# A change to a kernel

A Trainium2 kernel in raw Bass. Each change is traced through the code before it is run; then its result is given, and at the end why.

## The inputs

From the reference program:

~~~python
kernel_name = 'mk_perceiver_d2_seqx_r4_a83f61'
~~~

The reference program's inputs, by name, type and shape:

~~~text
x: float32 [16, 64, 256]
ctx_1024: float32 [16, 1601, 256]
mask_B_ik0: int32 [16]
mask_Bx1xSxS2_fk0: float32 [16, 1, 64, 1601]
L0_xattn_Wq: float32 [256, 256]
L0_xattn_Wk: float32 [256, 256]
L0_xattn_Wv: float32 [256, 256]
L0_xattn_Wo: float32 [256, 256]
L0_attn_time_decay: float32 [256]
L0_attn_time_first: float32 [256]
L0_attn_Wk_t: float32 [256, 256]
L0_attn_Wv_t: float32 [256, 256]
L0_attn_Wr_t: float32 [256, 256]
L0_attn_Wk_c: float32 [1024, 256]
L0_attn_Wv_c: float32 [256, 1024]
L0_attn_Wr_c: float32 [256, 256]
L0_attn_ln1_g: float32 [256]
L0_attn_ln1_b: float32 [256]
L0_attn_ln2_g: float32 [256]
L0_attn_ln2_b: float32 [256]
L0_attn_mix_k: float32 [256]
L0_attn_mix_v: float32 [256]
L0_attn_mix_r: float32 [256]
L0_attn_cmix_k: float32 [256]
L0_attn_cmix_r: float32 [256]
L0_ffn_Wr: float32 [256, 8]
L0_ffn_W1: float32 [8, 256, 1024]
L0_ffn_b1: float32 [8, 1024]
L0_ffn_W2: float32 [8, 1024, 256]
L0_ffn_b2: float32 [8, 256]
L1_xattn_Wq: float32 [256, 256]
L1_xattn_bq: float32 [256]
L1_xattn_Wk: float32 [256, 256]
L1_xattn_bk: float32 [256]
L1_xattn_Wv: float32 [256, 256]
L1_xattn_bv: float32 [256]
L1_xattn_Wo: float32 [256, 256]
L1_xattn_bo: float32 [256]
L1_attn_Wq: float32 [256, 256]
L1_attn_Wk: float32 [256, 128]
L1_attn_Wv: float32 [256, 128]
L1_attn_Wo: float32 [256, 256]
L1_attn_lambda_q1: float32 [8]
L1_attn_lambda_k1: float32 [8]
L1_attn_lambda_q2: float32 [8]
L1_attn_lambda_k2: float32 [8]
L1_attn_rms_w: float32 [16]
L1_ffn_w_router: float32 [256]
L1_ffn_w_block: float32 [256, 256]
~~~

## The kernel

This version passes the check below. Parts that the changes do not touch are left out, as marked.

~~~python
from contextlib import ExitStack
import numpy as np
import concourse.bass as bass
from concourse import mybir
F32 = mybir.dt.float32
F32R = mybir.dt.float32r
ACT = mybir.ActivationFunctionType
ALU = mybir.AluOpType
AX = mybir.AxisListType
P = 128
NB, T, D, KEYS = 16, 64, 256, 1601
TOK = NB * T
NT = TOK // P
HALVES = D // P
BANK = 512
PAIRS = 8
# ... lines 17 to 21 left out
CONST = {}
def shape_constants():
    r = np.arange(P)
    parts = []
    def put(name, a):
        a = np.asarray(a, np.float32)
        full = np.zeros((P, a.shape[1]), np.float32)
        full[:a.shape[0]] = a
        CONST[name] = (sum(x.shape[1] for x in parts), a.shape[1])
        parts.append(full)
    put("ident", np.eye(P))
    put("one", np.ones((P, 1)))
    put("max_rows", [[float(x >= 96 and (x - 96) // 4 == j) for j in range(4)] for x in r])
    put("sum_rows0", [[float(x == c // 32 * 32 + 16) for c in range(P)] for x in r])
    put("sum_rows1", [[float(x == c // 32 * 32) for c in range(P)] for x in r])
    put("head_of_pair", [[float(x % 32 // 16 == hh) for hh in range(2)] for x in r])
    put("same_query", [[float(x % T == c % T) for c in range(P)] for x in r])
    put("same_sequence", [[float(x // T == c // T) for c in range(P)] for x in r])
    put("own_column", [[float(x % T == c) for c in range(T)] for x in r])
    put("earlier_column", [[float(c < x % T) for c in range(T)] for x in r])
# ... lines 42 to 48 stand in the diff
    cos, sin = np.cos(freqs).astype(np.float32), np.sin(freqs).astype(np.float32)
    put("cos", np.stack([cos[:, x % 4] for x in r]))
    put("sin", np.stack([sin[:, x % 4] if x % 8 < 4 else -sin[:, x % 4] for x in r]))
    return np.concatenate(parts, axis=1)
CONSTANTS = shape_constants()
class Chip:
    def __init__(self, nc):
        self.nc, self.used = nc, []
    def sem(self, name):
        self.used.append(self.nc.alloc_semaphore(name))
        return self.used[-1]
    def end_stage(self):
        self.nc.clear_and_free_semaphores(self.used)
        self.nc.all_engine_barrier()
        self.used = []
def after(eng, sem, count):
    if not isinstance(count, int) or count > 0:
        eng.wait_ge(sem, count)
def counted(eng, sem):
    at = [0]
    def link(ins):
        at[0] += 1
        ins.then_inc(sem, 1)
        eng.wait_ge(sem, at[0])
# ... lines 73 to 87 left out
def norm_stage(nc, chip, x, y, yT, weights, affine=None, twice=False, more_sync=None, more_pool=None, tag=""):
    with ExitStack() as ctx:
        def sb(name, shape, dt=F32):
            return ctx.enter_context(nc.sbuf_tensor(name + tag, shape, dt))
        def sem(name):
            return chip.sem(name + tag)
# ... lines 94 to 96 left out
        ps = [ctx.enter_context(nc.psum_tensor(f"tr{i}{tag}", [P, BANK], F32)) for i in range(4)]
        chain, var_ready, std_ready, y_ready = (
            sem("norm_" + n) for n in ("chain", "var_ready", "std_ready", "y_ready"))
        turned, loaded = sem("norm_turned"), sem("norm_loaded")
# ... lines 101 to 133 left out
        def _(act):
# ... lines 135 to 139 left out
            for q in range(2):
                for h in range(HALVES):
                    act.wait_ge(turned, 2 * q + h + 1)
# ... lines 143 to 145 left out
                    else:
                        nc.scalar.activation(yT(h, q), src.rearrange("p (b t) -> p b t", t=T), ACT.Identity,
                                             scale=affine[0][:, h:h + 1], bias=affine[1][:, h:h + 1])
        @block.tensor
        def _(pe):
            for q in range(2):
                for n in range(4 * q, 4 * q + 4):
                    pe.wait_ge(y_ready, n + 1)
                    for h in range(HALVES):
                        ins = nc.tensor.transpose(ps[2 * q + h][:, P * (n % 4):P * (n % 4) + P],
                                                  z[:, n, P * h:P * h + P], chip.ident)
                        if n % 4 == 3:
                            ins.then_inc(turned, 1)
def chan(w):
    return w.rearrange("(c p) n -> p c n", p=P)
def query_stage(nc, chip, cross, yT, wq, bq, scale, qT, tag):
    with ExitStack() as ctx:
        ps = [ctx.enter_context(nc.psum_tensor(f"q{i}{tag}", [P, BANK], F32)) for i in range(4)]
# ... lines 164 to 193 left out
class Cross:
    def __init__(self, nc, chip, ctx, ctxT, tag):
        def sb(name, shape, dt=F32):
            return ctx.enter_context(nc.sbuf_tensor(name + tag, shape, dt))
# ... lines 198 to 206 left out
        at = 4 * m + j
# ... lines 208 to 212 left out
    def split(self, pool, m, j):
# ... lines 214 to 217 left out
        self.nc.gpsimd.tensor_tensor(self.xl[:, :, cols], self.raw[j % 2][:, :, 0:w],
                                     self.xh[:, :, cols].bitcast(F32), ALU.subtract).then_inc(self.ctx_ready, 1)
# ... lines 220 to 248 left out
def cross_attention(nc, chip, cross, qT, attnT, wk, wv, bk, bv, mask, late, late_in, tag):
# ... lines 250 to 255 left out
    with ExitStack() as ctx:
        def sb(name, shape, dt=F32):
            return ctx.enter_context(nc.sbuf_tensor(name + tag, shape, dt))
        def sem(name):
            return chip.sem(name + tag)
# ... lines 261 to 264 left out
        qs = [sb(f"q_stack{i}", [P, PAIRS, P], F32R) for i in range(2)]
        turn, high = sb("neg_max_cols", [P, PW]), sb("neg_max_hi", [P, 4], F32R)
        parts = sb("max_parts", [P, 4, 4])
        kept, rec, own0 = sb("out_copy", [P, P]), sb("rec", [P, P]), sb("own0", [P, T])
# ... lines 269 to 273 left out
        ST = [ctx.enter_context(nc.psum_tensor(f"scoresT{i}{tag}", [P, BANK], F32)) for i in range(2)]
        PJ = [ctx.enter_context(nc.psum_tensor(f"project{i}{tag}", [P, BANK], F32)) for i in range(2)]
        OUT = ctx.enter_context(nc.psum_tensor("values" + tag, [P, HALVES, P], F32))
# ... lines 277 to 282 left out
        scored, score_free, max_step, max_ready = sem("scored"), sem("score_free"), sem("max_step"), sem("max_ready")
        scoredT, exp_done, values_done, out_kept = sem("scoredT"), sem("exp_done"), sem("values_done"), sem("out_kept")
# ... lines 285 to 288 left out
        def rows(tile):
# ... lines 290 to 292 left out
        def wait_kept(eng, unit):
            eng.wait_ge(project_free[PROJECTION[unit] % 2], PROJECTION[unit] // 2 + 1)
        @block.sync
        def _(sp):
# ... lines 297 to 345 left out
            sp.wait_ge(ctx_ready, 4 * NB)
# ... lines 347 to 349 left out
        def _(pool):
# ... lines 351 to 355 left out
            def split_queries(m):
# ... lines 357 to 359 left out
                nc.gpsimd.tensor_tensor(qhl[:, 1, :, :], now, qhl[:, 0, :, :].bitcast(F32),
                                        ALU.subtract).then_inc(q_split, 1)
            def spread_queries(m):
# ... lines 363 to 365 left out
                nc.gpsimd.tensor_tensor(
# ... lines 367 to 369 left out
                    .to_broadcast([96, PAIRS, 2, T]), ALU.mult).then_inc(q_ready, 1)
                pool.wait_ge(q_ready, m + 1)
            def masks(m):
# ... lines 373 to 378 left out
                nc.gpsimd.tensor_tensor(out[T:P, 0:KEYS], raw[T:P, :], out[T:P, 0:KEYS].bitcast(F32),
                                        ALU.subtract).then_inc(mask_ready, 1)
# ... lines 381 to 396 left out
        def _(pe):
            def wait_bank(unit):
                after(pe, project_free[PROJECTION[unit] % 2], PROJECTION[unit] // 2)
            def k_unit(m, k):
                chunk, h, bank = k % 4, k // 4, bank_of(("k", m, k))
# ... lines 402 to 408 left out
            def v_unit(m, u):
                bank = bank_of(("v", m, u))
# ... lines 411 to 443 left out
            def scoresT(g, t):
                at, r, m, h = KT * g + t, rows(t), g // 2, g % 2
                bank, cols = ST[at % 2], slice(P * t, P * t + rows(t))
# ... lines 447 to 455 left out
                for j in range(4):
                    ins = nc.tensor.matmul(bank[0:r, P * j:P * j + P], stack[h][:, j, cols],
                                           qs[m % 2][:, 4 * h + j, :], start=not masked, stop=True,
                                           skip_group_check=masked)
                ins.then_inc(scoredT, 1)
            def values(g, t):
                at, r, m, h = KT * g + t, rows(t), g // 2, g % 2
                if t == 0:
                    after(pe, out_kept, g)
                if h == 0 and t % 2 == 0:
                    wait_kept(pe, ("v", m, t // 2))
                pe.wait_ge(exp_done, at + 1)
                for a in range(2):
                    for j in range(4):
                        ins = nc.tensor.matmul(OUT[PW * j:PW * j + PW, h, T * a:T * a + T],
                                               v[m % 2][0:r, PAIRS * t + 4 * h + j, 16 * a:16 * a + PW],
                                               eT[at % RING][0:r, P * j + T * a:P * j + T * a + T],
                                               start=t == 0 and a == 0, stop=t == KT - 1, skip_group_check=True)
                ins.then_inc(values_done, 1)
# ... lines 475 to 560 left out
            def largest(g, k):
                chunk, j, m, at = k // 4, k % 4, g // 2, SCORE["score", g, k]
                w = cross.width(chunk)
                if masked and k == 0 and g % 2 == 0:
                    dve.wait_ge(mask_step, 2 * m + 1)
                dve.wait_ge(scored, at + 1)
                if masked:
                    nc.vector.tensor_tensor_reduce(
                        SC[at % 3][:, 0:w], SC[at % 3][:, 0:w], mf[m % 2][:, BANK * chunk:BANK * chunk + w], 1.0, NEG,
                        ALU.add, ALU.max, parts[:, j, chunk:chunk + 1]).then_inc(score_free, 1)
                else:
                    nc.vector.reduce_max(parts[:, j, chunk:chunk + 1], SC[at % 3][:, 0:w], AX.X).then_inc(score_free, 1)
# ... lines 573 to 627 left out
def output_stage(nc, chip, attnT, wo, bo_row, late_in, loads, tag):
    with ExitStack() as ctx:
        ps = [ctx.enter_context(nc.psum_tensor(f"o{i}{tag}", [P, BANK], F32)) for i in range(4)]
        done, ones_set = chip.sem("o_done" + tag), chip.sem("ones" + tag)
        ones = ctx.enter_context(nc.sbuf_tensor("ones" + tag, [1, P], F32))
        block = ctx.enter_context(nc.Block())
        @block.tensor
        def _(pe):
            pe.wait_ge(ones_set, 1)
            if late_in is not None:
                pe.wait_ge(late_in, 16 * loads)
            for n in range(NT):
                out = ps[n // 2][:, D * (n % 2):D * (n % 2) + D]
                for c in range(HALVES):
                    ins = nc.tensor.matmul(out, attnT[:, c, P * n:P * n + P], wo[:, c, :], start=c == 0,
                                           stop=c == 1 and bo_row is None)
                if bo_row is not None:
                    ins = nc.tensor.matmul(out, ones[:, :], bo_row, start=False, stop=True)
                if n % 2:
                    ins.then_inc(done, 1)
        @block.vector
        def _(dve):
            nc.vector.memset(ones[:, :], 1.0).then_inc(ones_set, 1)
            for q in range(NT // 2):
                dve.wait_ge(done, q + 1)
                nc.vector.tensor_tensor(chip.x[:, 2 * q:2 * q + 2, :],
                                        chip.x[:, 2 * q:2 * q + 2, :],
                                        ps[q][:, :].rearrange("p (a c) -> p a c", c=D), ALU.add)
# ... lines 656 to 659 left out
        def sb(name, shape, dt=F32):
            return ctx.enter_context(nc.sbuf_tensor(name + tag, shape, dt))
        y, shifted = sb("y", [P, NT, D]), sb("shifted", [P, HALVES, NB, T + 1])
# ... lines 663 to 677 left out
        norm_stage(nc, chip, chip.x, y, target, weights, affine=(cols["ln1_g"], cols["ln1_b"]), twice=True, tag=tag)
# ... lines 679 to 684 left out
        now, before = shifted[:, h, :, 1:T + 1], shifted[:, h, :, 0:T]
# ... lines 686 to 688 left out
def time_mix(nc, chip, y, shifted, mixes, first, wt, tag):
    EPS = 1e-8
    with ExitStack() as ctx:
        def sb(name, shape, dt=F32):
            return ctx.enter_context(nc.sbuf_tensor(name + tag, shape, dt))
        def sem(name):
            return chip.sem(name + tag)
        rest = sb("rest", [P, 5, HALVES])
        mixed, part = [sb(f"mixed{i}", [P, HALVES, TOK]) for i in range(3)], sb("part", [P, NB, T])
# ... lines 698 to 702 left out
        ps = [ctx.enter_context(nc.psum_tensor(f"tm{i}{tag}", [P, BANK], F32)) for i in range(8)]
        chain, mixed_ready, projected, kept = sem("chain"), sem("mixed_ready"), sem("projected"), sem("kept")
# ... lines 705 to 769 left out
        def _(pe):
            for i, n in enumerate(("Wk_t", "Wv_t", "Wr_t")):
                pe.wait_ge(mixed_ready, i + 1)
                for h in range(HALVES):
                    for q in range(2):
                        bank = 4 * (i % 2) + 2 * h + q
# ... lines 776 to 805 left out
def channel_mix(nc, chip, y, shifted, mixes, wrc, wkc, wvc, tag):
    FC = wvc.shape[1]
    with ExitStack() as ctx:
        def sb(name, shape, dt=F32):
            return ctx.enter_context(nc.sbuf_tensor(name + tag, shape, dt))
        def sem(name):
            return chip.sem(name + tag)
        rest, part = sb("crest", [P, 5, HALVES]), sb("cpart", [P, NB, T])
# ... lines 814 to 817 left out
        chain, mixed_ready, up, relu, squared = (sem("cchain"), sem("cmixed_ready"), sem("up"), sem("relu"),
                                                 sem("squared"))
# ... lines 820 to 874 left out
        def _(pool):
            for u in range(2 * FC):
                pool.wait_ge(relu, u + 1)
                t = hidden[:, u % FC, BANK * (u // FC):BANK * (u // FC) + BANK]
                nc.gpsimd.tensor_tensor(t, t, t, ALU.mult).then_inc(squared, 1)
# ... lines 880 to 882 left out
def dispatch_tables():
    r = np.arange(P)
    parts = []
    def put(name, a):
        a = np.asarray(a, np.float32) * np.ones((P, 1), np.float32)
        TABLE[name] = (sum(x.shape[1] for x in parts), a.shape[1])
        parts.append(a)
# ... lines 890 to 900 left out
def experts_stage(nc, chip, dram, tag):
    w1_d, w2_d, b1_d = dram["L0_ffn_W1"], dram["L0_ffn_W2"], dram["L0_ffn_b1"]
    with ExitStack() as ctx:
        def sb(name, shape, dt=F32):
            return ctx.enter_context(nc.sbuf_tensor(name + tag, shape, dt))
        def sem(name):
            return chip.sem(name + tag)
        y, yT, wr = sb("y", [P, NT, D]), sb("yT", [P, HALVES, TOK]), sb("wr", [P, HALVES, E])
# ... lines 909 to 919 left out
def dispatched_experts(nc, chip, y, yT, wr, tables, b1, b2, w1_d, w2, w2_in, tag):
    CHUNKS, RING = 4, 3
    with ExitStack() as ctx:
        def sb(name, shape, dt=F32):
            return ctx.enter_context(nc.sbuf_tensor(name + tag, shape, dt))
        def sem(name):
            return chip.sem(name + tag)
# ... lines 927 to 942 left out
        comb = [ctx.enter_context(nc.psum_tensor(f"comb{i}{tag}", [P, BANK], F32)) for i in range(4)]
        chain, hi_done, y_split = sem("chain"), sem("hi_done"), sem("y_split")
        logits_done, shifted, exps, key_ready, counted_all = (
            sem(n) for n in ("logits_done", "shifted", "exps", "key_ready", "counted_all"))
# ... lines 947 to 958 left out
        def wide(t, n):
            return t.rearrange("p (n o) -> p n o", o=1).to_broadcast([P, t.shape[1], n])
        def rows(t, n):
# ... lines 962 to 975 left out
        def _(pool):
            nc.gpsimd.tensor_copy(yh[:, :, :], y[:, :, :]).then_inc(hi_done, 1)
            pool.wait_ge(hi_done, 1)
            nc.gpsimd.tensor_tensor(yl[:, :, :], y[:, :, :], yh[:, :, :].bitcast(F32), ALU.subtract).then_inc(y_split, 1)
        @block.tensor
        def _(pe):
            def dispatch(k):
                w = places(k)
                for piece in range(2):
# ... lines 985 to 987 left out
                    for c in range(HALVES):
                        for i in range(NT // 2):
                            n, bank = NT // 2 * piece + i, comb[2 * (k % 2) + c]
# ... lines 991 to 1018 left out
            def combine(s):
                pe.wait_ge(permT_ready, s + 1)
                pe.wait_ge(o_ready, s + 1)
                for n in range(NT):
                    bank = comb[n // 2][:, D * (n % 2):D * (n % 2) + D]
                    nc.tensor.matmul(bank, permT[s % 2][:, P * n:P * n + P], o[s % 2][0][:, :], start=False, stop=False,
                                     skip_group_check=True)
# ... lines 1026 to 1037 left out
            for n in range(NT):
                left = NT - n
                ins = nc.tensor.matmul(counts3[:, n + 1:NT + 1, :], table("ones"),
                                       key[:, n:n + 1, :].to_broadcast([P, left, E]), start=False, stop=n == NT - 1,
                                       skip_group_check=True)
# ... lines 1043 to 1074 left out
        def _(act):
            def keep_sorted(k):
                for c in range(HALVES):
                    act.wait_ge(sorted_done, 2 * k + c + 1)
                    nc.scalar.activation(ysT[:, c, BANK * k:BANK * k + places(k)], comb[2 * (k % 2) + c][:, 0:places(k)],
                                         ACT.Copy).then_inc(sorted_kept, 1)
            def gelu(s):
                for f in range(FC):
# ... lines 1083 to 1086 left out
                    nc.scalar.activation(g[s % 2][:, f, :], hid[f // 4][:, P * (f % 4):P * (f % 4) + P], ACT.Gelu,
                                         bias=b1_slot[:, s, f:f + 1]).then_inc(gelu_done, 1)
            def keep_hi(s):
                act.wait_ge(down_done, s + 1)
                after(act, combined, s - 1)
                nc.scalar.activation(o[s % 2][0][:, :], out[:, :], ACT.Copy).then_inc(o_hi_done, 1)
            act.wait_ge(shifted, 1)
            nc.scalar.activation(lg[:, :, :], lg[:, :, :], ACT.Exp).then_inc(exps, 1)
            act.wait_ge(key_turned, 1)
            for i in range(2):
                nc.scalar.activation(keyT[:, 4 * i:4 * i + 4, :], hid[i][0:E, :].rearrange("p (n c) -> p n c", c=P),
                                     ACT.Copy).then_inc(key_kept, 1)
# ... lines 1099 to 1101 left out
            for i in range(2):
                nc.scalar.activation(posT[:, BANK * i:BANK * i + BANK], hid[i][:, :], ACT.Copy).then_inc(pos_kept, 1)
# ... lines 1104 to 1112 left out
        def _(dve):
# ... lines 1114 to 1126 left out
            def keep_lo(s):
                dve.wait_ge(o_hi_done, s + 1)
                nc.vector.tensor_tensor(o[s % 2][1][:, :], out[:, :], o[s % 2][0][:, :].bitcast(F32),
                                        ALU.subtract).then_inc(o_ready, 1)
# ... lines 1131 to 1133 left out
            nc.vector.tensor_tensor(lg[:, :, :], lg[:, :, :], wide(top[:, :], E), ALU.subtract).then_inc(shifted, 1)
# ... lines 1135 to 1140 left out
            nc.vector.tensor_tensor(key[:, :, :], key[:, :, :], wide(best[:, :], E), ALU.is_equal).then_inc(key_ready, 1)
# ... lines 1142 to 1162 left out
            nc.vector.tensor_tensor(diag[:, :, :], rows(chip.ident, NT), wide(pos[:, :], P), ALU.mult).then_inc(diag_ready, 1)
# ... lines 1164 to 1166 left out
            link(nc.vector.tensor_tensor(
                b1_wide[:, :, :].rearrange("p s (f e) -> p s f e", e=E),
                upto[:, :, :].rearrange("p s (f e) -> p s f e", f=1).to_broadcast([P, SLOTS, FC, E]),
                b1[:, :, :].rearrange("p e (s f) -> p s f e", s=1).to_broadcast([P, SLOTS, FC, E]), ALU.mult))
            nc.vector.tensor_reduce(b1_slot[:, :, :].rearrange("p s f -> p (s f)"),
                                    b1_wide[:, :, :].rearrange("p s (f e) -> p (s f) e", e=E), AX.X,
# ... lines 1173 to 1180 left out
                dve.wait_ge(combined, SLOTS + n // 2 * 2 + 1)
                nc.vector.scalar_tensor_tensor(chip.x[:, n, :], comb[n // 2][:, D * (n % 2):D * (n % 2) + D],
                                               pmax[:, n:n + 1], chip.x[:, n, :], ALU.mult, ALU.add)
def differential_stage(nc, chip, dram, tag):
    U, S, KV, HD = 16, T, 8, 8
    LAMBDA_INIT = 0.8 - 0.6 * float(np.exp(-0.3 * 12))
    with ExitStack() as ctx:
        def sb(name, shape, dt=F32):
            return ctx.enter_context(nc.sbuf_tensor(name + tag, shape, dt))
        def sem(name):
            return chip.sem(name + tag)
        yT, wo = sb("yT", [P, HALVES, TOK]), sb("wo", [P, HALVES, D])
        wq, wk, wv = sb("wq", [P, HALVES, 2 * D]), sb("wk", [P, HALVES, D]), sb("wv", [P, HALVES, P])
        lam, gain = sb("lam", [P, 4, HD]), sb("gain", [P, 2 * HD])
        with nc.sbuf_tensor("y" + tag, [P, NT, D], F32) as y:
            def all_rows(a):
                return a.rearrange("(o d) -> o d", o=1).to_broadcast([P, a.shape[0]])
            weights = [(wq[:, :, :], chan(dram["dWq"])), (wk[:, :, :], chan(dram["dWk"])),
                       (wv[:, :, :], chan(dram["L1_attn_Wv"])), (wo[:, :, :], chan(dram["dWo"])),
                       (gain[:, :], all_rows(dram["L1_attn_rms_w"]))]
# ... lines 1201 to 1209 stand in the diff
            lp, ls = [c2.enter_context(nc.sbuf_tensor(n + tag, s, F32)) for n, s in
                      (("lp", [P, 2, HD]), ("ls", [P, 4]))]
            pj = [c2.enter_context(nc.psum_tensor(f"dj{i}{tag}", [P, BANK], F32)) for i in range(8)]
            chain, projected, rotated, v_done, lam_in, lam_out, doubled = [
                chip.sem(n + tag) for n in ("dchain", "dprojected", "rotated", "dv_done",
                                                                  "lam_in", "lam_out", "doubled")]
            block = c2.enter_context(nc.Block())
            @block.gpsimd
            def _(pool):
                for c in range(HALVES):
# ... lines 1220 to 1236 stand in the diff
                for b in range(NB):
                    if b % 4 == 0:
                        pe.wait_ge(rotated, 3 + b // 8)
                    for c in range(HALVES):
                        ins = nc.tensor.matmul(pj[4 + b // 4][:, P * (b % 4):P * (b % 4) + P],
                                               twice[:, c, b, :, :].rearrange("p a t -> p (a t)"),
                                               wv[:, c, :], start=c == 0, stop=c == 1)
                    if b % 4 == 3:
                        ins.then_inc(v_done, 1)
            @block.vector
            def _(dve):
                link = counted(dve, chain)
# ... lines 1249 to 1454 stand in the diff
        def sb(name, shape, dt=F32):
            return ctx.enter_context(nc.sbuf_tensor(name + tag, shape, dt))
        def sem(name):
            return chip.sem(name + tag)
        y, yT, w, wr = sb("y", [P, NT, D]), sb("yT", [P, HALVES, TOK]), sb("w", [P, HALVES, D]), sb("wr", [P, D])
        norm_stage(nc, chip, chip.x, y, lambda h, q: yT[:, h, BANK * q:BANK * q + BANK],
                   [(w[:, :, :], chan(dram["L1_ffn_w_block"])),
                    (wr[:, :], dram["L1_ffn_w_router"].rearrange("(o d) -> o d", o=1).to_broadcast([P, D]))], tag=tag)
        prod, out = sb("prod", [P, NT, D]), sb("gelu", [P, NT, D])
        score, mine, rank, rest = [sb(n, [P, NT]) for n in ("score", "mine", "rank", "rest")]
        own, others, above, equal = [sb(n, [P, NT, T]) for n in ("own", "others", "above", "equal")]
        pr = ctx.enter_context(nc.psum_tensor("pr" + tag, [P, BANK], F32))
        pm = [ctx.enter_context(nc.psum_tensor(f"pm{i}{tag}", [P, BANK], F32)) for i in range(4)]
        chain, own_ready, spread, projected, gelus = [sem(n) for n in ("fchain", "own_ready", "spread", "fprojected",
                                                                       "gelus")]
        block = ctx.enter_context(nc.Block())
        def wide(t, n):
            return t[:, :].rearrange("p (n o) -> p n o", o=1).to_broadcast([P, NT, n])
        def table(name):
            return chip.cst(name).rearrange("p (o t) -> p o t", o=1).to_broadcast([P, NT, T])
        @block.tensor
        def _(pe):
            for n in range(NT):
                for c in range(HALVES):
                    ins = nc.tensor.matmul(pm[n // 2][:, D * (n % 2):D * (n % 2) + D], yT[:, c, P * n:P * n + P],
                                           w[:, c, :], start=c == 0, stop=c == 1)
                if n % 2:
                    ins.then_inc(projected, 1)
            pe.wait_ge(own_ready, 1)
            nc.tensor.matmul(pr[:, :], chip.cst("same_sequence"), own[:, :, :].rearrange("p n t -> p (n t)"),
                             start=True, stop=True).then_inc(spread, 1)
        @block.scalar
        def _(act):
            for i in range(4):
                act.wait_ge(projected, i + 1)
# ... lines 1490 to 1492 left out
        def _(dve):
# ... lines 1494 to 1497 left out
            nc.vector.tensor_tensor(own[:, :, :], table("own_column"), wide(score, T), ALU.mult).then_inc(own_ready, 1)
# ... lines 1499 to 1516 left out
def cross_stage(nc, chip, dram, layer, tag, mask):
    with ExitStack() as ctx:
        def sb(name, shape, dt=F32):
            return ctx.enter_context(nc.sbuf_tensor(name + tag, shape, dt))
        qT, cross = sb("qT", [P, HALVES, TOK]), Cross(nc, chip, ctx, dram["ctxT"], tag)
        bq, bk, bv = sb("bq", [P, HALVES]), sb("bk", [P, HALVES]), sb("bv", [P, HALVES])
        wo, bo, late_in = cross.raw[0][:, :, 0:D], cross.raw[1][0:1, 0, 0:D], chip.sem("late_in" + tag)
# ... lines 1524 to 1527 left out
        with ExitStack() as ctx2:
            split = [[ctx2.enter_context(nc.sbuf_tensor(n + tag, [P, HALVES, D], F32R))
                      for n in (w + "_hi", w + "_lo")] for w in ("wk", "wv")]
            with ExitStack() as ctx3:
                y, yT, wq, wk, wv = [ctx3.enter_context(nc.sbuf_tensor(n + tag, [P, *s], F32)) for n, s in
# ... lines 1533 to 1571 left out
        chip = Chip(nc)
        chip.x = ctx.enter_context(nc.sbuf_tensor("x", [P, NT, D], F32))
        chip.const = ctx.enter_context(nc.sbuf_tensor("const", list(CONSTANTS.shape), F32))
        chip.cst = lambda name: chip.const[:, CONST[name][0]:CONST[name][0] + CONST[name][1]]
        chip.ident = chip.cst("ident")
# ... lines 1577 to 1597 left out
def laid_out(inputs):
# ... lines 1599 to 1611 left out
    wq = a["L1_attn_Wq"].reshape(D, 8, 2, 2, 8).transpose(0, 2, 1, 3, 4)
    wk = a["L1_attn_Wk"].reshape(D, 8, 2, 8)
# ... lines 1614 to 1618 left out
def kernel(**inputs):
# ... lines 1620 to 1623 left out
    dram = {k: nc.dram_tensor("in_" + k, v.shape, mybir.dt.from_np(v.dtype), kind="ExternalInput").ap()
# ... lines 1625 to 1628 left out
~~~

## The check

Each version is built for the chip and then run in the instruction-level simulator with its race detector on. The run must end, and the outputs must be finite and agree with the reference within bounds. A version can fail by a data race, a semaphore race, a deadlock, NaN or inf, wrong values, a read of memory that it has not written, or a refusal by the build. The simulator fills memory that was never written with NaN and refuses most reads of bytes that still belong to an earlier tile. The race detector takes semaphore waits and drains, with what follows from them, as order. Queue order serves between TensorE's matmuls and transposes, except in the row-tile case below; on another engine it does not order a compute instruction's write after an earlier compute instruction's read, whatever the distance. It also counts as data races, when nothing orders them, two engines on one PSUM bank and 32-partition quadrant, reads included; two matmuls from different row tiles of one tiling mode into one bank and quadrant; and two Pool instructions in which different Q7 cores both read or both write the same 16 partitions, the cores being counted from each operand's start partition. A wait on an engine's compute instruction covers its earlier compute instructions. Most reads of SBUF or PSUM bytes last written under another tensor's name are refused, padding included.

## Change 1, to the kernel above

~~~diff
--- before.py
+++ after.py
@@ -42,7 +42,7 @@
     put("causal", [[0.0 if c <= x % T else NEG for c in range(T)] for x in r])
     put("restart", [[NEG if c == 0 else 0.0 for c in range(T)] for x in r])
     put("row_half_of_head", [[float(c // 16 % 2 == x // T) for c in range(P)] for x in r])
-    put("unit_rows", [[float(x // 8 == u) for u in range(16)] for x in r])
+    put("unit_in_quarter", [[float(x % 32 // 8 == u) for u in range(4)] for x in r])
     put("expert_order", [[float(8 - e) for e in range(8)] for x in r])
     inv = 1.0 / 10000.0 ** (np.arange(0, 8, 2, dtype=np.float32) / 8)
     freqs = np.outer(np.arange(T, dtype=np.float32), inv)
@@ -1201,9 +1201,11 @@
             weights += [(lam[:, i, :], all_rows(dram["L1_attn_lambda_" + n])) for i, n in
                         enumerate(("q1", "k1", "q2", "k2"))]
             norm_stage(nc, chip, chip.x, y, lambda h, q: yT[:, h, BANK * q:BANK * q + BANK], weights, tag=tag)
-        qT, kT, v = sb("qT", [P, 2, TOK]), sb("kT", [P, TOK]), sb("v", [P, NB, P])
-        heads = sb("heads", [P, NB, P])
-        unit_weight = sb("unit_weight", [P, U])
+        q, kT, v = sb("q", [P, NB, 2, T]), sb("kT", [P, TOK]), sb("v", [P, NB, P])
+        kb = sb("k_block", [P, NB, 4, T])
+        heads, gained, sq = sb("heads", [P, NB, P]), sb("gained", [P, NB, P]), sb("sq", [P, NB, P])
+        ms, minus_lam = sb("ms", [P, NB * KV]), sb("minus_lam", [P, 1])
+        eye, causal = sb("eye", [P, P], F32R), sb("causal_wide", [P, KV, T], F32R)
         with ExitStack() as c2:
             twice = c2.enter_context(nc.sbuf_tensor("twice" + tag, [P, HALVES, NB, 2, T], F32))
             rot = [c2.enter_context(nc.sbuf_tensor(f"rot{i}{tag}", [P, BANK], F32)) for i in range(2)]
@@ -1220,17 +1222,25 @@
                     src = yT[:, c, :].rearrange("p (b t) -> p b t", t=T)
                     for a in range(2):
                         nc.gpsimd.tensor_copy(twice[:, c, :, a, :], src).then_inc(doubled, 1)
+                for i in range(2):
+                    pool.wait_ge(rotated, i + 1)
+                    nc.gpsimd.tensor_tensor(
+                        kb[:, 8 * i:8 * i + 8, :, :],
+                        kT[:, BANK * i:BANK * i + BANK].rearrange("p (b u t) -> p b u t", u=1, t=T)
+                        .to_broadcast([P, 8, 4, T]),
+                        chip.cst("unit_in_quarter").rearrange("p (b u t) -> p b u t", b=1, t=1)
+                        .to_broadcast([P, 8, 4, T]), ALU.mult)
             @block.tensor
             def _(pe):
                 for i in range(3):
-                    for q in range(2):
+                    for part in range(2):
                         for sw in range(2):
-                            bank = (4 * i + 2 * q + sw) % 8
+                            bank = (4 * i + 2 * part + sw) % 8
                             if i == 2:
-                                pe.wait_ge(rotated, q + 1)
-                            w = wq[:, :, D * sw + P * i:D * sw + P * i + P] if i < 2 else wk[:, :, P * sw:P * sw + P]
+                                pe.wait_ge(rotated, part + 1)
+                            w = wk[:, :, P * sw:P * sw + P] if i == 0 else wq[:, :, D * sw + P * i - P:D * sw + P * i]
                             for c in range(HALVES):
-                                ins = nc.tensor.matmul(pj[bank][:, :], w[:, c, :], yT[:, c, BANK * q:BANK * q + BANK],
+                                ins = nc.tensor.matmul(pj[bank][:, :], w[:, c, :], yT[:, c, BANK * part:BANK * part + BANK],
                                                        start=c == 0, stop=c == 1)
                         ins.then_inc(projected, 1)
                 pe.wait_ge(doubled, 4)
@@ -1249,206 +1259,206 @@
                 for i in range(2):
                     link(nc.vector.tensor_tensor(lp[:, i, :], lam[:, 2 * i, :], lam[:, 2 * i + 1, :], ALU.mult))
                 nc.vector.tensor_reduce(ls[:, 0:2], lp[:, :, :], AX.X, ALU.add).then_inc(lam_in, 1)
+                nc.vector.tensor_copy(eye[:, :], chip.ident)
+                nc.vector.tensor_copy(causal[:, :, :], chip.cst("causal").rearrange("p (o t) -> p o t", o=1)
+                                      .to_broadcast([P, KV, T]))
+                link(nc.vector.tensor_scalar(gain[:, :], gain[:, :], 1.0 - LAMBDA_INIT, None, ALU.mult))
                 for i in range(3):
-                    for q in range(2):
-                        bank = (4 * i + 2 * q) % 8
-                        dve.wait_ge(projected, 2 * i + q + 1)
-                        after(dve, rotated, 2 * i + q)
+                    for part in range(2):
+                        bank = (4 * i + 2 * part) % 8
+                        dve.wait_ge(projected, 2 * i + part + 1)
+                        after(dve, rotated, 2 * i + part)
                         for sw, table in enumerate(("cos", "sin")):
                             link(nc.vector.tensor_tensor(
                                 rot[sw][:, :].rearrange("p (b t) -> p b t", t=T),
                                 pj[bank + sw][:, :].rearrange("p (b t) -> p b t", t=T),
                                 chip.cst(table).rearrange("p (o t) -> p o t", o=1).to_broadcast([P, NB // 2, T]),
                                 ALU.mult))
-                        out = (qT[:, i, :] if i < 2 else kT[:, :])[:, BANK * q:BANK * q + BANK]
-                        nc.vector.tensor_tensor(out, rot[0][:, :], rot[1][:, :], ALU.add).then_inc(rotated, 1)
+                        out = kT[:, BANK * part:BANK * part + BANK].rearrange("p (b t) -> p b t", t=T) if i == 0 \
+                            else q[:, 8 * part:8 * part + 8, i - 1, :]
+                        nc.vector.tensor_tensor(out, rot[0][:, :].rearrange("p (b t) -> p b t", t=T),
+                                                rot[1][:, :].rearrange("p (b t) -> p b t", t=T),
+                                                ALU.add).then_inc(rotated, 1)
                 dve.wait_ge(lam_out, 1)
                 link(nc.vector.tensor_tensor(ls[:, 2:3], ls[:, 0:1], ls[:, 1:2], ALU.subtract))
-                link(nc.vector.memset(unit_weight[:, :], 1.0))
-                link(nc.vector.tensor_scalar(ls[:, 3:4], ls[:, 2:3], LAMBDA_INIT, -1.0, ALU.add, ALU.mult))
-                nc.vector.tensor_scalar(unit_weight[:, :].rearrange("p (k m) -> p k m", m=2)[:, :, 1],
-                                        unit_weight[:, :].rearrange("p (k m) -> p k m", m=2)[:, :, 1],
-                                        ls[:, 3:4], None, ALU.mult)
+                nc.vector.tensor_scalar(minus_lam[:, :], ls[:, 2:3], LAMBDA_INIT, -1.0, ALU.add, ALU.mult)
+                for i in range(4):
+                    dve.wait_ge(v_done, i + 1)
+                    nc.vector.tensor_tensor(v[:, 4 * i:4 * i + 4, :], pj[4 + i][:, :].rearrange("p (a c) -> p a c", c=P),
+                                            chip.cst("row_half_of_head").rearrange("p (a c) -> p a c", a=1)
+                                            .to_broadcast([P, 4, P]), ALU.mult)
             @block.scalar
             def _(act):
                 act.wait_ge(lam_in, 1)
                 nc.scalar.activation(ls[:, 0:2], ls[:, 0:2], ACT.Exp).then_inc(lam_out, 1)
-                for i in range(4):
-                    act.wait_ge(v_done, i + 1)
-                    nc.scalar.activation(v[:, 4 * i:4 * i + 4, :], pj[4 + i][:, :].rearrange("p (a c) -> p a c", c=P),
-                                         ACT.Copy)
-        causal_maps(nc, chip, qT, kT, v, heads, unit_weight, tag)
-        ALL = NB * KV
+        causal_maps(nc, chip, q, kb, v, eye, causal, gain, minus_lam, heads, gained, sq, ms, tag)
+        headsT = yT
         with ExitStack() as c3:
-            sq = c3.enter_context(nc.sbuf_tensor("sq" + tag, [P, NB, P], F32))
-            ms = c3.enter_context(nc.sbuf_tensor("ms" + tag, [P, ALL], F32))
             pt = [c3.enter_context(nc.psum_tensor(f"ht{i}{tag}", [P, BANK], F32)) for i in range(4)]
-            chain, squared, mean_ready, root, normed, turned = [
-                chip.sem(n + tag) for n in ("nchain", "nsq", "nmean", "nroot", "normed", "nturned")]
+            chain, mean_ready, root, normed, turned = [
+                chip.sem(n + tag) for n in ("nchain", "nmean", "nroot", "normed", "nturned")]
             block = c3.enter_context(nc.Block())
-            def groups(t):
-                return t[:, :, :].rearrange("p b (k d) -> p (b k) d", d=2 * HD)
             @block.scalar
             def _(act):
-                nc.scalar.activation(sq[:, :, :], heads[:, :, :], ACT.Square).then_inc(squared, 1)
                 act.wait_ge(mean_ready, 1)
                 nc.scalar.activation(ms[:, :], ms[:, :], ACT.Sqrt).then_inc(root, 1)
                 for i in range(4):
                     act.wait_ge(turned, i + 1)
                     nc.scalar.activation(
-                        qT[:, :, 4 * T * i:4 * T * i + 4 * T].rearrange("p r (b t) -> p b r t", t=T),
+                        headsT[:, :, 4 * T * i:4 * T * i + 4 * T].rearrange("p r (b t) -> p b r t", t=T),
                         pt[i][:, :].rearrange("p (b r t) -> p b r t", r=2, t=T), ACT.Copy)
             @block.vector
             def _(dve):
                 link = counted(dve, chain)
-                link(nc.vector.tensor_scalar(gain[:, :], gain[:, :], 1.0 - LAMBDA_INIT, None, ALU.mult))
-                dve.wait_ge(squared, 1)
-                link(nc.vector.tensor_reduce(ms[:, :], groups(sq), AX.X, ALU.add))
                 nc.vector.tensor_scalar(ms[:, :], ms[:, :], 1.0 / (2 * HD), 1e-6, ALU.mult,
                                         ALU.add).then_inc(mean_ready, 1)
                 dve.wait_ge(root, 1)
                 link(nc.vector.reciprocal(ms[:, :], ms[:, :]))
-                link(nc.vector.tensor_tensor(groups(heads), groups(heads), ms[:, :].rearrange(
-                    "p (a o) -> p a o", o=1).to_broadcast([P, ALL, 2 * HD]), ALU.mult))
-                nc.vector.tensor_tensor(groups(heads), groups(heads), gain[:, :].rearrange(
-                    "p (o d) -> p o d", o=1).to_broadcast([P, ALL, 2 * HD]), ALU.mult).then_inc(normed, 1)
+                for i in range(4):
+                    part = gained[:, 4 * i:4 * i + 4, :].rearrange("p b (k d) -> p (b k) d", d=2 * HD)
+                    nc.vector.tensor_tensor(part, part, ms[:, 32 * i:32 * i + 32].rearrange("p (a o) -> p a o", o=1)
+                                            .to_broadcast([P, 32, 2 * HD]), ALU.mult).then_inc(normed, 1)
             @block.tensor
             def _(pe):
-                pe.wait_ge(normed, 1)
                 for b in range(NB):
-                    ins = nc.tensor.transpose(pt[b // 4][:, P * (b % 4):P * (b % 4) + P], heads[:, b, :], chip.ident)
+                    if b % 4 == 0:
+                        pe.wait_ge(normed, b // 4 + 1)
+                    ins = nc.tensor.transpose(pt[b // 4][:, P * (b % 4):P * (b % 4) + P], gained[:, b, :], chip.ident)
                     if b % 4 == 3:
                         ins.then_inc(turned, 1)
-        output_stage(nc, chip, qT, wo, None, None, 0, tag)
-def causal_maps(nc, chip, qT, kT, v, heads, unit_weight, tag):
+        output_stage(nc, chip, headsT, wo, None, None, 0, tag)
+def causal_maps(nc, chip, q, kb, v, eye, causal, gain, minus_lam, heads, gained, sq, ms, tag):
     U, KV, HD = 16, 8, 8
+    SCALE = HD ** -0.5
     with ExitStack() as ctx:
         def sb(name, shape, dt=F32):
             return ctx.enter_context(nc.sbuf_tensor(name + tag, shape, dt))
         def sem(name):
             return chip.sem(name + tag)
-        kb = [sb(f"k_block{i}", [P, U, T]) for i in range(2)]
-        qs, vs = [[sb(f"{n}_now{i}", [P, P]) for i in range(2)] for n in ("q", "v")]
         sc = [sb(f"sc{i}", [P, U, T]) for i in range(2)]
-        mx, sm, rc = [sb(n, [P, 2, U]) for n in ("umax", "usum", "urec")]
+        mx, sm = [sb(n, [P, 2, U]) for n in ("umax", "usum")]
+        rc, ratio = sb("urec", [P, 2, U]), sb("ratio", [P, 2, KV])
         diff = [sb(f"diff{i}", [P, KV, T]) for i in range(2)]
         dT = [sb(f"dT{i}", [P, 4, P]) for i in range(2)]
         ps = [ctx.enter_context(nc.psum_tensor(f"ds{i}{tag}", [P, 2 * BANK], F32)) for i in range(2)]
         pt = [ctx.enter_context(nc.psum_tensor(f"dt{i}{tag}", [P, BANK], F32)) for i in range(2)]
         po = [ctx.enter_context(nc.psum_tensor(f"do{i}{tag}", [P, BANK], F32)) for i in range(2)]
-        blocks_ready, scored, shifted, exp_done, waits_passed = (sem("blocks_ready"), sem("scored"), sem("shifted"),
-                                                                 sem("exp_done"), sem("waits_passed"))
-        taken, maxed, weight_step, diffed, turned, moved, valued, kept = [
-            sem("m_" + n) for n in ("taken", "maxed", "weight_step", "diffed", "turned", "moved", "valued", "kept")]
+        scored, max_step, maxed, exp_done = sem("scored"), sem("max_step"), sem("maxed"), sem("exp_done")
+        weight_step, diffed, turned, moved, valued, kept, squared = [
+            sem("m_" + n) for n in ("weight_step", "diffed", "turned", "moved", "valued", "kept", "squared")]
         block = ctx.enter_context(nc.Block())
         def wide(a):
-            return a.rearrange("p (u o) -> p u o", o=1).to_broadcast([P, U, T])
-        def bodies(eng, body):
-            body(0, 0)
-            body(1, 1)
-            with eng.Fori(1, NB // 2) as i:
-                body(2 * i, 0)
-                body(2 * i + 1, 1)
-        def known(b, least):
-            return not isinstance(b, int) or b >= least
+            return a.rearrange("p (u o) -> p u o", o=1).to_broadcast([P, a.shape[1], T])
         @block.gpsimd
         def _(pool):
-            def passed(sem_, count):
-                pool.wait_ge(sem_, count)
-                pool.sem_inc(waits_passed, 1)
-            def body(b, par):
-                if known(b, 2):
-                    passed(scored, b - 1)
-                nc.gpsimd.tensor_tensor(kb[par][:, :, :],
-                                        kT[:, bass.ds(T * b, T)].rearrange("p (o t) -> p o t", o=1)
-                                        .to_broadcast([P, U, T]), wide(chip.cst("unit_rows")), ALU.mult)
-                nc.gpsimd.tensor_copy(qs[par][:, :].rearrange("p (r t) -> p r t", t=T), qT[:, :, bass.ds(T * b, T)])
-                if known(b, 2):
-                    passed(valued, b - 1)
-                nc.gpsimd.tensor_tensor(vs[par][:, :], v[:, bass.ds(b, 1), :].rearrange("p o c -> p (o c)"),
-                                        chip.cst("row_half_of_head"), ALU.mult).then_inc(blocks_ready, 1)
-                passed(maxed, b + 1)
-                nc.gpsimd.tensor_tensor(sc[par][:, :, :], sc[par][:, :, :], wide(mx[:, par, :]),
-                                        ALU.subtract).then_inc(shifted, 1)
-            bodies(pool, body)
+            for b in range(NB):
+                pool.wait_ge(kept, b + 1)
+                nc.gpsimd.tensor_tensor(sq[:, b, :], heads[:, b, :], heads[:, b, :], ALU.mult).then_inc(squared, 1)
+                nc.gpsimd.tensor_tensor(gained[:, b, :].rearrange("p (k d) -> p k d", d=2 * HD),
+                                        heads[:, b, :].rearrange("p (k d) -> p k d", d=2 * HD),
+                                        gain[:, :].rearrange("p (o d) -> p o d", o=1).to_broadcast([P, KV, 2 * HD]),
+                                        ALU.mult)
         @block.tensor
         def _(pe):
-            def scores(b, par):
-                pe.wait_ge(blocks_ready, b + 1)
-                after(pe, taken, b - 1)
+            def scores(b):
+                after(pe, exp_done, b - 1)
                 for i in range(2):
-                    ins = nc.tensor.matmul(ps[par][:, BANK * i:BANK * i + BANK], qs[par][:, :],
-                                           kb[par][:, 8 * i:8 * i + 8, :].rearrange("p u t -> p (u t)"),
-                                           start=True, stop=True)
+                    bank = ps[b % 2][:, BANK * i:BANK * i + BANK]
+                    nc.tensor.matmul(bank, eye[:, :], causal[:, :, :].rearrange("p u t -> p (u t)"),
+                                     start=True, stop=False, skip_group_check=True)
+                    for k in range(2):
+                        rows = slice(64 * i + 32 * k, 64 * i + 32 * k + 32)
+                        ins = nc.tensor.matmul(bank[:, 4 * T * k:4 * T * k + 4 * T],
+                                               q[rows, b, :, :].rearrange("p r t -> p (r t)"),
+                                               kb[rows, b, :, :].rearrange("p u t -> p (u t)"),
+                                               start=False, stop=k == 1, skip_group_check=True)
                 ins.then_inc(scored, 1)
-            def values(b, par):
+            def values(b):
                 pe.wait_ge(diffed, b + 1)
+                after(pe, moved, b - 1)
                 for c in range(4):
-                    ins = nc.tensor.transpose(pt[par][:, P * c:P * c + P],
-                                              diff[par][:, 2 * c:2 * c + 2, :].rearrange("p k t -> p (k t)"),
+                    ins = nc.tensor.transpose(pt[b % 2][:, P * c:P * c + P],
+                                              diff[b % 2][:, 2 * c:2 * c + 2, :].rearrange("p k t -> p (k t)"),
                                               chip.ident)
                 ins.then_inc(turned, 1)
                 pe.wait_ge(moved, b + 1)
                 after(pe, kept, b - 1)
                 for c in range(4):
-                    ins = nc.tensor.matmul(po[par][:, 4 * HD * c:4 * HD * c + 4 * HD], dT[par][:, c, :],
-                                           vs[par][:, 4 * HD * c:4 * HD * c + 4 * HD], start=True, stop=True)
+                    ins = nc.tensor.matmul(po[b % 2][:, 4 * HD * c:4 * HD * c + 4 * HD], dT[b % 2][:, c, :],
+                                           v[:, b, 4 * HD * c:4 * HD * c + 4 * HD], start=True, stop=True)
                 ins.then_inc(valued, 1)
-            def body(b, par):
-                scores(b, par)
-                if known(b, 1):
-                    values(b - 1, 1 - par)
-            bodies(pe, body)
-            values(NB - 1, 1)
+            scores(0)
+            for b in range(NB):
+                if b + 1 < NB:
+                    scores(b + 1)
+                if b:
+                    values(b - 1)
+            values(NB - 1)
         @block.scalar
         def _(act):
-            def move(b, par):
-                act.wait_ge(turned, b + 1)
-                nc.scalar.activation(dT[par][:, :, :], pt[par][:, :].rearrange("p (a c) -> p a c", c=P),
-                                     ACT.Copy).then_inc(moved, 1)
-            def body(b, par):
-                act.wait_ge(shifted, b + 1)
-                nc.scalar.activation(sc[par][:, :, :], sc[par][:, :, :], ACT.Exp).then_inc(exp_done, 1)
-                if known(b, 1):
-                    move(b - 1, 1 - par)
-            bodies(act, body)
-            move(NB - 1, 1)
+            for b in range(NB):
+                act.wait_ge(maxed, b + 1)
+                after(act, diffed, b - 1)
+                for u in range(U):
+                    ins = nc.scalar.activation(sc[b % 2][:, u, :], ps[b % 2][:, T * u:T * u + T], ACT.Exp, scale=SCALE,
+                                               bias=mx[:, b % 2, u:u + 1], accum_out=sm[:, b % 2, u:u + 1])
+                ins.then_inc(exp_done, 1)
         @block.vector
         def _(dve):
-            def take(b, par):
+            def largest(b):
                 dve.wait_ge(scored, b + 1)
-                nc.vector.scalar_tensor_tensor(
-                    sc[par][:, :, :], ps[par][:, :].rearrange("p (u t) -> p u t", t=T), HD ** -0.5,
-                    chip.cst("causal").rearrange("p (o t) -> p o t", o=1).to_broadcast([P, U, T]),
-                    ALU.mult, ALU.add).then_inc(taken, 1)
-                dve.wait_ge(taken, b + 1)
-                nc.vector.tensor_reduce(mx[:, par, :], sc[par][:, :, :], AX.X, ALU.max).then_inc(maxed, 1)
-            def weigh(b, par):
+                after(dve, exp_done, b - 1)
+                nc.vector.tensor_reduce(mx[:, b % 2, :], ps[b % 2][:, :].rearrange("p (u t) -> p u t", t=T), AX.X,
+                                        ALU.max).then_inc(max_step, 1)
+                dve.wait_ge(max_step, b + 1)
+                nc.vector.tensor_scalar(mx[:, b % 2, :], mx[:, b % 2, :], -SCALE, None, ALU.mult).then_inc(maxed, 1)
+            def weigh(b):
                 def step(ins, k):
                     ins.then_inc(weight_step, 1)
-                    dve.wait_ge(weight_step, 4 * b + k)
+                    dve.wait_ge(weight_step, 3 * b + k)
                 dve.wait_ge(exp_done, b + 1)
-                step(nc.vector.tensor_reduce(sm[:, par, :], sc[par][:, :, :], AX.X, ALU.add), 1)
-                step(nc.vector.reciprocal(rc[:, par, :], sm[:, par, :]), 2)
-                step(nc.vector.tensor_tensor(rc[:, par, :], rc[:, par, :], unit_weight[:, :], ALU.mult), 3)
-                step(nc.vector.tensor_tensor(sc[par][:, :, :], sc[par][:, :, :], wide(rc[:, par, :]), ALU.mult), 4)
-                maps = sc[par][:, :, :].rearrange("p (k m) t -> p k m t", m=2)
-                nc.vector.tensor_tensor(diff[par][:, :, :], maps[:, :, 0, :], maps[:, :, 1, :],
+                sums, inverse = [t[:, b % 2, :].rearrange("p (k m) -> p k m", m=2) for t in (sm, rc)]
+                maps = sc[b % 2][:, :, :].rearrange("p (k m) t -> p k m t", m=2)
+                step(nc.vector.reciprocal(rc[:, b % 2, :], sm[:, b % 2, :]), 1)
+                step(nc.vector.scalar_tensor_tensor(ratio[:, b % 2, :], inverse[:, :, 1], minus_lam[:, :], sums[:, :, 0],
+                                                    ALU.mult, ALU.mult), 2)
+                step(nc.vector.tensor_tensor(diff[b % 2][:, :, :], maps[:, :, 1, :], wide(ratio[:, b % 2, :]),
+                                             ALU.mult), 3)
+                nc.vector.tensor_tensor(diff[b % 2][:, :, :], maps[:, :, 0, :], diff[b % 2][:, :, :],
                                         ALU.add).then_inc(diffed, 1)
-            def keep(b, par):
+            def move(b):
+                dve.wait_ge(turned, b + 1)
+                after(dve, valued, b - 1)
+                nc.vector.tensor_copy(dT[b % 2][:, :, :], pt[b % 2][:, :].rearrange("p (a c) -> p a c", c=P)
+                                      ).then_inc(moved, 1)
+            def keep(b):
                 dve.wait_ge(valued, b + 1)
-                nc.vector.tensor_scalar(heads[:, bass.ds(b, 1), :].rearrange("p o c -> p (o c)"), po[par][:, 0:P],
-                                        1.0, None, ALU.mult).then_inc(kept, 1)
-            def body(b, par):
-                take(b, par)
-                if known(b, 2):
-                    keep(b - 2, par)
-                if known(b, 1):
-                    weigh(b - 1, 1 - par)
-            bodies(dve, body)
-            keep(NB - 2, 0)
-            weigh(NB - 1, 1)
-            keep(NB - 1, 1)
+                inverse = rc[:, b % 2, :].rearrange("p (k m) -> p k m", m=2)[:, :, 0:1]
+                nc.vector.tensor_tensor(heads[:, b, :].rearrange("p (k d) -> p k d", d=2 * HD),
+                                        po[b % 2][:, 0:P].rearrange("p (k d) -> p k d", d=2 * HD),
+                                        inverse.to_broadcast([P, KV, 2 * HD]), ALU.mult).then_inc(kept, 1)
+            def squares(i):
+                dve.wait_ge(squared, 4 * i + 4)
+                nc.vector.tensor_reduce(ms[:, 32 * i:32 * i + 32],
+                                        sq[:, 4 * i:4 * i + 4, :].rearrange("p b (k d) -> p (b k) d", d=2 * HD), AX.X,
+                                        ALU.add)
+            largest(0)
+            for b in range(NB):
+                if b:
+                    if b >= 2:
+                        keep(b - 2)
+                    weigh(b - 1)
+                if b + 1 < NB:
+                    largest(b + 1)
+                if b:
+                    move(b - 1)
+                if b % 4 == 3 and b > 4:
+                    squares(b // 4 - 1)
+            keep(NB - 2)
+            weigh(NB - 1)
+            move(NB - 1)
+            keep(NB - 1)
+            squares(3)
 def depths_stage(nc, chip, dram, tag):
     KEPT = float(int(T * 0.75))
     with ExitStack() as ctx:
~~~

### Trace

1. Hunks in order.
 - Constants: `unit_rows` (16 columns) becomes `unit_in_quarter` (4 columns, `x % 32 // 8 == u`).
 - Buffers: `q` [P,16,2,64] replaces `qT`. New are `kb` [P,16,4,64], `gained`, `sq`, `ms`, `minus_lam`, and `eye` and `causal` in F32R. `unit_weight` goes.
 - Projection block, Pool: two `kb` multiplies after `rotated` 1 and 2.
 - Projection block, PE: k is projected first, then both q parts; banks follow `(4 * i + 2 * part + sw) % 8`.
 - Projection block, DVE: `eye`, `causal` and `gain` are prepared, rotation writes `kT` or `q`, and `v` is masked out of `pj[4 + i]`. ACT keeps only the Exp of `ls`.
 - Norm block: Square and the first reduce move out; `gained` is scaled in four parts and turned into `headsT = yT`.
 - `causal_maps`: the runtime loop is unrolled. Scores become a mask matmul plus two 32-row matmuls per bank. ACT takes exp from PSUM with sums, DVE forms `diff`, moves `dT` and keeps `heads`, and Pool makes `sq` and `gained`.

2. Projection banks. i=0 uses banks 0-3, i=1 uses 4-7, i=2 uses 0-3 again. At i=2, part 0, PE waits `rotated` 1, which follows the reads of banks 0 and 1; part 1 waits 2, for banks 2 and 3. The v matmuls go to `pj[4 + b // 4]` and wait `rotated`, `3 + b // 8`: b=0 and b=4 wait 3 (banks 4, 5 read), b=8 and b=12 wait 4 (banks 6, 7 read). No bank is overwritten early.

3. Who writes `kT` before Pool reads it? i=0, part 0 and part 1 write it and increment `rotated` to 1 and 2; Pool waits `i + 1`, with columns BANK*i. `unit_in_quarter` has 4 columns, viewed as `(b u t)` with b=t=1 and broadcast to [P,8,4,64], which matches `kb[:, 8i:8i+8]`. All operands are SBUF, which Pool can access. `rot` is rewritten only after `after(dve, rotated, 2 * i + part)`, which covers its previous readers. Those bytes are ordered.

4. DVE in that block. `ls[:, 2:3]` comes after `lam_out`, and `link` waits before `minus_lam` reads it. The v multiply waits `v_done`, i+1, and reads one PSUM operand plus an SBUF constant. PE then writes bank 4+i+1 while DVE reads bank 4+i, which are different banks. `eye`, `causal`, `v` and `minus_lam` are first read in the next block. `gain` is scaled once, linked.

5. Indices of the score matmuls. Partition 32r+8u+d holds unit 4r+u. For i=1, k=1, rows are 96..127 and the columns of bank 1 are 256..511, so units 12..15, as `ps[b % 2]` viewed `(u t)` with t=64 requires. Stationary `q[rows, b, :, :]` is [32, 128], moving is [32, 256], and the output is 128 partitions by 256 columns. Values and shapes are as intended.

6. Accumulation bits. The mask matmul has `start=True` over the whole 512-column bank, so it clears and sets every column's bit; the two later ones have `start=False` and add onto it. On that point the group is sound.

7. Do the two 32-row matmuls share a bank without order? In `scores(b)`, i=0: `bank = ps[b % 2][:, 0:512]`. k=0 has `rows` 0..31, thus row tile 0; k=1 has `rows` 32..63, thus row tile 32. Both contract over 32 partitions and give 128 output columns of the array, so they are of one tiling mode. Both write `bank`, all four quadrants, at columns 0..255 and 256..511 of the same 2 KiB. Disjoint columns do not separate them: the Trainium skill's PSUM page says different row tiles may not access one bank at the same time, that software must synchronise them, and that such writes raise the collision error. Its TensorE page explains that the row tile follows from the operands' start partition and that matmuls on distinct row groups run concurrently, starting about 4 ns apart.

8. Is there a wait between the pair? The loop `for k in range(2)` issues both back to back; only the last one of i=1 gets `ins.then_inc(scored, 1)`. No `pe.wait_ge` stands between k=0 and k=1, and the only wait in `scores` is `after(pe, exp_done, b - 1)` at the top, skipped for b=0. The stated check lets TensorE queue order serve except across row tiles, which is exactly this pair. The same holds for i=1 with row tiles 64 and 96 in bank 1. It first arises at `scores(0)` and recurs at b=7 and b=15, thirty-two pairs in all. The mask matmul is a full 128-row one, so it is of another mode and is not the pair in question. The race follows from the printed lines on every schedule.

9. The remaining cross-engine flow, briefly. `largest(b)` waits `scored` b+1 and `exp_done` b-1, so `mx[b % 2]` was read by exp b-2. ACT waits `maxed` b+1, so DVE has left `ps[b % 2]`, and `diffed` b-1 frees `sc` and `sm`. `scores(b)` waits `exp_done` b-1 before refilling `ps[b % 2]`. At b=15 these are 16, 14, 16, 14 and 14. The counts agree.

10. Could `rc[b % 2]` be overwritten while `keep(b - 2)` reads it? Between `keep(b-2)` and `weigh(b)` DVE runs `weigh(b-1)`, whose `dve.wait_ge(weight_step, 3 * b + k)` covers its earlier instructions. `diff[b % 2]` is rewritten in `weigh(b)`; its PE readers in `values(b-2)` are behind `turned`, which `move(b-2)` has waited on. `dT` waits `valued` b-1, `pt` waits `moved` b-1, `po` waits `kept` b-1. These are closed by their own waits.

11. Deadlock check: PE order is scores(0), scores(1), scores(2), values(0), and so on. values(0) needs `diffed` 1, from weigh(0) in DVE trip 1; DVE then runs largest(2), needing scores(2), which PE issues after `exp_done` 1, available. move(0) follows and keep(0) in trip 2. The tail keep(14), move(15), keep(15) is met by values(14) and values(15), and weigh(15) by ACT's exp of b=15. Pool waits `kept` b+1 and DVE `squares(3)` waits 16, with 16 increments. Nothing locks.

12. Norm block: `ms` has four slices from `squares(0..3)`, issued at b=7, 11, 15 and the end, so all are written. `headsT` is `yT`, whose readers ended with the projection block. `gained` is written by Pool for all 16 b. No fault there.

13. Weighing: the row-tile pair of steps 7 and 8 is certain and met at the first scores of `causal_maps`; no other step left a fault open. The forecast is a data race report on a PSUM bank between two score matmuls from different row tiles.

Verdict before the run: it fails with a data race (chance of passing: 6 in 100).

### Result

The version failed with a data race.

~~~text
PsumBankConflict: PSUM bank conflict (core 0): PE WRITE(ds0_e) and the earlier PE WRITE(ds0_e) both use PSUM bank 0, partitions 0-31, and nothing orders them: the earlier instruction is PE instruction #16781 and engine PE is only synchronized with PE instructions through #16779. PSUM collision: two Tensor Engine matmuls from different row tiles (stationary operands at SBUF partitions 0 and 32, tiling mode 32x128) write the same PSUM bank quadrant (partitions 0-127 and 0-127) without ordering. The PE array runs different row tiles of one tiling mode concurrently; on trn2 this is NRT error 1004 (PSUM_COLLISION) at 4 or more fp32 columns per matmul and silently wrong sums at 1-2 columns.
Prior Instruction I-35769 :  PE Matmult out=[dt.float32@ds0_e_set:[[1024, 128], [1, 256]]] in=[dt.float32@k_block_e_set:[[4096, 32], [1, 256]], dt.float32@q_e_set:[[2048, 32], [1, 128]]] start_tensor_calc=False stop_tensor_calc=False tile_size=(32, 128) tile_position=(0, 0) 
Current Instruction I-35770 :  PE Matmult out=[dt.float32@ds0_e_set+256:[[1024, 128], [1, 256]]] in=[dt.float32@k_block_e_set+131072:[[4096, 32], [1, 256]], dt.float32@q_e_set+65536:[[2048, 32], [1, 128]]] start_tensor_calc=False stop_tensor_calc=True tile_size=(32, 128) tile_position=(32, 0) 
~~~

## Trying a fix

Steps 7 and 8 found this. The message's #16781 is the `k=1` matmul at partition 32 and its predecessor the `k=0` one at 0, both in bank 0 of `ds0_e`; PE is synchronized only through #16779. A completion wait must separate each such pair, in bank 1 too.

~~~diff
--- before.py
+++ after.py
@@ -1345,4 +1345,5 @@
         po = [ctx.enter_context(nc.psum_tensor(f"do{i}{tag}", [P, BANK], F32)) for i in range(2)]
         scored, max_step, maxed, exp_done = sem("scored"), sem("max_step"), sem("maxed"), sem("exp_done")
+        half_scored = sem("half_scored")
         weight_step, diffed, turned, moved, valued, kept, squared = [
             sem("m_" + n) for n in ("weight_step", "diffed", "turned", "moved", "valued", "kept", "squared")]
@@ -1368,4 +1369,7 @@
                                      start=True, stop=False, skip_group_check=True)
                     for k in range(2):
+                        if k:
+                            ins.then_inc(half_scored, 1)
+                            pe.wait_ge(half_scored, 2 * b + i + 1)
                         rows = slice(64 * i + 32 * k, 64 * i + 32 * k + 32)
                         ins = nc.tensor.matmul(bank[:, 4 * T * k:4 * T * k + 4 * T],
~~~

Each `k=0` matmul now increments `half_scored`, and PE waits for `2 * b + i + 1` before `k=1`, ending at 32 after 32 increments. The increment precedes its own wait, so no cycle arises. Reuse of a bank two trips later is already behind `exp_done`. The cost is one semaphore and 32 completion waits on PE. What remains is a hidden fault in wrong values or in the rewritten flow, which recounting did not show. Chance of passing: 90 in 100.

The patched version passed the check.

The run confirms that ordering the two slices clears the report and leaves outputs within bounds; the patched version was not run on a chip. The wait is the order that the rule asks for, so the patch cures the fault. It gives up the overlap of the two row tiles in each bank. The cause's "#16781 is the `k=1` matmul" is false: the message gives "the earlier instruction is PE instruction #16781", the `k=0` write.

## Why change 1 failed

The rule that decides the case comes from the stated check and the Trainium skill's PSUM page: different row tiles of one tiling mode may not write one bank and quadrant together, and queue order does not separate them. Before the change, one matmul over all 128 partitions filled each bank, so no second row tile existed. A chip would be harmed too: the page gives error 1004 at 4 or more fp32 columns, and each matmul here has 256 (not run).

The trace in hindsight. The forecast was right. Step 7 found the two row tiles in one bank, and step 8 decided it by showing that nothing stands between the matmuls. Recounted: 16 values of b times two banks gives the thirty-two pairs, and the waits at b=15 are 16, 14, 16, 14 and 14. The pass of the patched version, which keeps the rest of the kernel, supports the closings in steps 2 to 6 and 9 to 12 on the simulator only; the score matmuls of steps 5 and 6 ran there with their operands and flags unchanged. No step named a second fault. Step 1 lists `sq` and `ms` among the new buffers, but the norm block already had both; the change only allocates them earlier.

To carry over. When a change splits a matmul's contraction into partition slices, compare the start partitions of the slices that write one PSUM bank and quadrant: different row tiles of one tiling mode need a wait or an explicit drain between them, or outputs in separate banks or quadrants, even with disjoint columns.
